# A change to a kernel

A Trainium2 kernel in raw Bass. Each change is traced through the code before it is run; then its result is given, and at the end why.

## The inputs

From the reference program:

~~~python
kernel_name = 'mk_adj_seq_d1_adj_r2_ac45ef'
_drawn_inputs = setup_inputs
def setup_inputs(seed: int=0):
    np.random.seed(seed)
    _w = jnp.asarray
    def _rec_inputs():
        import jax
        import jax.numpy as jnp
        _gk = jax.random.key(seed)
        x = -0.0005207 + 1.001 * jax.random.normal(jax.random.fold_in(_gk, 1), (8, 2048, 128), jnp.float32)
        _w = (1.0 + jnp.arange(2048, dtype=jnp.float32)) ** (-0.5)
        _w = _w / _w.mean()
        _pij = jnp.clip(0.000976562 * _w[:, None] * _w[None, :], 0.0, 1.0)
        _a = jax.random.uniform(jax.random.fold_in(_gk, 2), (8, 2048, 2048)) < _pij
        _a = jnp.logical_or(_a, jnp.eye(2048, dtype=bool))
        _af = _a.astype(jnp.float32)
        _af = _af * jax.random.uniform(jax.random.fold_in(_gk, 3), (8, 2048, 2048), jnp.float32, 0.05, 1)
        adj = _af
        return (x, adj)
    x, adj = _rec_inputs()
    def _L0_gnn_setup():
        import jax, jax.numpy as jnp
        import numpy as np
        ALPHA = 0.2
        key = jax.random.key(seed)
        ks = jax.random.split(key, 6)
        B, N, F_IN, F_OUT = (4, 2048, 128, 128)
        return {'input': jax.random.normal(ks[0], (B, N, F_IN), dtype=jnp.float32), 'adj': jax.random.uniform(ks[1], (B, N, N), dtype=jnp.float32), 'W': jax.random.normal(ks[2], (F_IN, F_OUT), dtype=jnp.float32) * (np.sqrt(2.0) / np.sqrt(F_IN)), 'a1': jax.random.normal(ks[3], (F_OUT, 1), dtype=jnp.float32) * 0.1, 'a2': jax.random.normal(ks[4], (F_OUT, 1), dtype=jnp.float32) * 0.1, 'bias': jax.random.normal(ks[5], (N, F_OUT), dtype=jnp.float32) * 0.02}
    _L0_gnn_all = _L0_gnn_setup()
    _L0_gnn_in = {k: v for k, v in _L0_gnn_all.items() if k in ('W', 'a1', 'a2', 'bias')}
    del _L0_gnn_all
    return {'x': x, 'adj': adj, 'L0_gnn_W': _L0_gnn_in['W'], 'L0_gnn_a1': _L0_gnn_in['a1'], 'L0_gnn_a2': _L0_gnn_in['a2'], 'L0_gnn_bias': _L0_gnn_in['bias']}
def setup_inputs(seed=0):
    import zlib
    import numpy as np
    out = dict(_drawn_inputs(seed))
    spreads = {}
    factors = {'L0_gnn_a1': 3.197, 'L0_gnn_a2': 2.793, 'L0_gnn_bias': 2.837}
    for name, (base, spread) in spreads.items():
        noise = np.random.default_rng([zlib.crc32(name.encode()), seed]).standard_normal(out[name].shape)
        drawn = base * np.exp(spread * noise) if base else spread * noise
        out[name] = jnp.asarray(drawn.astype(out[name].dtype))
    for name, factor in factors.items():
        out[name] = (out[name] * factor).astype(out[name].dtype)
    return out
~~~

## The kernel

This version passes the check below.

~~~python
from contextlib import ExitStack
import concourse.bass as bass
from concourse import mybir
ALU = mybir.AluOpType
ACT = mybir.ActivationFunctionType
AX_X = mybir.AxisListType.X
F32 = mybir.dt.float32
P = 128
CHUNK = 512
SLOPE = 0.2
NEG_BIG = -3.4028234663852886e38
AT_BANKS = 3
BLOCK_BUFS = 4
UNIT_COLS = 256
UNIT_BUFS = 4
def gat_kernel(
    nc: bass.Bass,
    x: bass.AP,
    adj: bass.AP,
    W: bass.AP,
    a1: bass.AP,
    a2: bass.AP,
    bias: bass.AP,
    out: bass.AP,
):
    B, N, F = x.shape
    O = W.shape[1]
    assert F == P and O == P and N % CHUNK == 0
    BLOCKS = N // P
    CHUNKS = N // CHUNK
    PER_CHUNK = CHUNK // P
    AT_PER_BATCH = BLOCKS * CHUNKS
    HCOLS = O + 2
    H_PER_BANK = CHUNK // HCOLS
    UNITS = N // UNIT_COLS
    PER_UNIT = UNIT_COLS // P
    assert UNITS % UNIT_BUFS == 0 and BLOCKS % BLOCK_BUFS == 0
    at_bank = [i % AT_BANKS for i in range(AT_PER_BATCH)]
    def chunk_before(i):
        j = i - 1
        while at_bank[j % AT_PER_BATCH] != at_bank[i]:
            j -= 1
        return j
    h_parts = [list(range(a, min(a + H_PER_BANK, BLOCKS))) for a in range(0, BLOCKS, H_PER_BANK)]
    NH = len(h_parts)
    O_PIECES = [(1 + q // 2, q % 2, "O", q) for q in range(CHUNKS)]
    X_PIECES = [(3 + q // 2, q % 2, "X", q) for q in range(CHUNKS)]
    H_PIECES = [(5 + q // 2, q % 2, "H", q) for q in range(NH)]
    F_PIECES = [(9 + q // 2, q % 2, "F", q) for q in range(CHUNKS)]
    NEXT_PIECES = X_PIECES + H_PIECES + F_PIECES
    PER_BODY = len(O_PIECES) + len(NEXT_PIECES)
    def pieces(first, last):
        found = ([] if first else O_PIECES) + ([] if last else NEXT_PIECES)
        return sorted(found)
    FIRST_PIECES = [(kind, part) for _, _, kind, part in NEXT_PIECES]
    FIRST_F = len(X_PIECES) + NH
    def drained_by(i, engine):
        return (i + 1 - engine) // 2
    def side_base(b):
        if isinstance(b, int) and b == 0:
            return 0
        if isinstance(b, int) and b == B:
            return PER_BODY * (b - 1)
        return PER_BODY * b - len(O_PIECES)
    HALVES = [slice(0, BLOCKS // 2), slice(BLOCKS // 2, BLOCKS)]
    adj_units = adj.rearrange("b (t p) (u c) -> b u p t c", p=P, c=UNIT_COLS)
    x_rows = x.rearrange("b (t p) f -> b p t f", p=P)
    out_rows = out.rearrange("b (t p) f -> b p t f", p=P)
    bias_rows = bias.rearrange("(t p) f -> p t f", p=P)
    with ExitStack() as ctx:
        def sb(name, shape):
            return ctx.enter_context(nc.sbuf_tensor(name, shape, F32))
        def psum(name, shape):
            return ctx.enter_context(nc.psum_tensor(name, shape, F32))
        def sem(name):
            return ctx.enter_context(nc.semaphore(name))
        adj_sb = sb("adj_sb", [P, UNIT_BUFS, BLOCKS, UNIT_COLS])
        block = sb("block", [P, BLOCK_BUFS, N])
        f1_all = sb("f1_all", [P, 2, N])
        h_all = sb("h_all", [P, 2, BLOCKS, HCOLS])
        f1_col = sb("f1_col", [P, BLOCKS])
        x_in = sb("x_in", [P, BLOCKS, F])
        xT = sb("xT", [P, N])
        x_bias = sb("x_bias", [P, 2, BLOCKS, F])
        bias_sb = sb("bias_sb", [P, BLOCKS, F])
        outT_sb = sb("outT_sb", [P, N])
        out_sb = sb("out_sb", [P, BLOCKS, O])
        hn = sb("hn", [P, 2, O])
        chunk_max = sb("chunk_max", [P, 2, CHUNKS])
        neg_max = sb("neg_max", [P, 2, 1])
        z_sum = sb("z_sum", [P, 2, 1])
        z_inv = sb("z_inv", [P, 2, 1])
        ident = sb("ident", [P, P])
        w_ext = sb("w_ext", [P, HCOLS])
        wT = sb("wT", [P, P])
        a12 = sb("a12", [P, 2])
        outT_ps = psum("outT_ps", [P, CHUNKS, CHUNK])
        at_ps = psum("at_ps", [P, AT_BANKS, CHUNK])
        side_ps = psum("side_ps", [P, CHUNK])
        weights_landed = sem("weights_landed")
        bias_landed = sem("bias_landed")
        x_landed = sem("x_landed")
        x_added = sem("x_added")
        adj_landed = [sem(f"adj_landed{i}") for i in range(UNIT_BUFS)]
        zeroed = sem("zeroed")
        ident_ready = sem("ident_ready")
        wT_made = sem("wT_made")
        wT_copied = sem("wT_copied")
        wa_made = sem("wa_made")
        w_ext_ready = sem("w_ext_ready")
        adj_transposed = sem("adj_transposed")
        t_done = sem("t_done")
        e_done = sem("e_done")
        s_done = sem("s_done")
        max_done = sem("max_done")
        exp_done = sem("exp_done")
        inv_done = sem("inv_done")
        hn_done = sem("hn_done")
        mm_done = sem("mm_done")
        outT_copied = sem("outT_copied")
        first_made = sem("first_made")
        first_drained = [sem("first_drained_act"), sem("first_drained_dve")]
        side_made = sem("side_made")
        side_drained = sem("side_drained")
        f1_copied = sem("f1_copied")
        out_stored = sem("out_stored")
        code = ctx.enter_context(nc.Block())
        def batches(eng, body):
            body(0, True, False)
            with eng.Fori(1, B - 1) as b:
                body(b, False, False)
            body(B - 1, False, True)
        def wait(eng, s, value):
            if not isinstance(value, int) or value > 0:
                eng.wait_ge(s, value)
        def parity(b):
            return b % 2
        def piece_copy(b, kind, part, bank):
            if kind == "X":
                return xT[:, part * CHUNK:(part + 1) * CHUNK], bank
            if kind == "H":
                rows = h_parts[part]
                return (h_all[:, parity(b), rows[0]:rows[-1] + 1, :],
                        bank[:, 0:len(rows) * HCOLS].rearrange("p (r c) -> p r c", c=HCOLS))
            return f1_all[:, parity(b), part * CHUNK:(part + 1) * CHUNK], bank
        def first_piece(i):
            kind, part = FIRST_PIECES[i]
            return piece_copy(0, kind, part, outT_ps[:, i % CHUNKS, :])
        @code.sync
        def _(sp):
            sp.dma_start(w_ext[:, 0:O], W).then_inc(weights_landed, 16)
            sp.dma_start(a12[:, 0:1], a1).then_inc(weights_landed, 16)
            sp.dma_start(a12[:, 1:2], a2).then_inc(weights_landed, 16)
            for half in HALVES:
                sp.dma_start(x_in[:, half], x_rows[0, :, half]).then_inc(x_landed, 16)
            def load_adj(b, m, wait_for):
                if wait_for is not None:
                    sp.wait_ge(adj_transposed, wait_for)
                sp.dma_start(adj_sb[:, m % UNIT_BUFS], adj_units[b, m]).then_inc(
                    adj_landed[m % UNIT_BUFS], 16)
            def load_x(b, x_pieces):
                if isinstance(b, int) and b == 1:
                    sp.wait_ge(first_made, x_pieces)
                else:
                    sp.wait_ge(side_made, x_pieces)
                sp.wait_ge(x_added, CHUNKS * b)
                for half in HALVES:
                    sp.dma_start(x_in[:, half], x_rows[b, :, half]).then_inc(x_landed, 16)
            def store_out(b):
                sp.wait_ge(side_drained, side_base(b + 1) + len(O_PIECES))
                sp.dma_start(out_rows[b], out_sb[:]).then_inc(out_stored, 16)
            per_unit = PER_UNIT * CHUNKS
            def load_batch(b, first, last):
                for m in range(UNITS):
                    count = b * UNITS + m - UNIT_BUFS + 1
                    if not first and m == 6:
                        store_out(b - 1)
                    load_adj(b, m, None if first and m < UNIT_BUFS else count * per_unit)
                    if first and m == 1:
                        for half in HALVES:
                            sp.dma_start(bias_sb[:, half], bias_rows[:, half]).then_inc(bias_landed, 16)
                    if first and m == 2:
                        load_x(1, len(X_PIECES))
                    if not first and not last and m == 0:
                        load_x(b + 1, side_base(b) - len(NEXT_PIECES) + len(X_PIECES))
            batches(sp, load_batch)
            for q in range(CHUNKS):
                sp.wait_ge(side_drained, side_base(B) + q + 1)
                rows = slice(q * PER_CHUNK, (q + 1) * PER_CHUNK)
                sp.dma_start(out_rows[B - 1, :, rows], out_sb[:, rows]).then_inc(out_stored, 16)
            sp.wait_ge(out_stored, 16 * (B - 1 + CHUNKS))
        @code.gpsimd
        def _(pool):
            pool.memset(ident[:], 0.0).then_inc(zeroed, 1)
            pool.wait_ge(zeroed, 1)
            pool.affine_select(out=ident[:], in_=ident[:], compare_op=ALU.not_equal, fill=1.0, base=0,
                               pattern=[[-1, P]], channel_multiplier=1).then_inc(ident_ready, 1)
            def add_bias(b, q):
                rows = slice(q * PER_CHUNK, (q + 1) * PER_CHUNK)
                pool.tensor_tensor(x_bias[:, parity(b), rows, :], x_in[:, rows, :], bias_sb[:, rows, :],
                                   ALU.add).then_inc(x_added, 1)
            def copy_f1(b, side_count):
                pool.wait_ge(side_drained, side_count)
                pool.tensor_copy(f1_col[:], h_all[:, parity(b), :, O]).then_inc(f1_copied, 1)
            for engine in range(2):
                pool.wait_ge(first_drained[engine], drained_by(FIRST_F, engine))
            pool.tensor_copy(f1_col[:], h_all[:, 0, :, O]).then_inc(f1_copied, 1)
            pool.wait_ge(bias_landed, 32)
            pool.wait_ge(x_landed, 32)
            for q in range(CHUNKS):
                add_bias(0, q)
            def body(b, first, last):
                for n in range(BLOCKS):
                    k = BLOCKS * b + n
                    if not last and n == 8:
                        copy_f1(b + 1, side_base(b) + sum(1 for p in pieces(first, last) if p[2] in "OXH"))
                    pool.wait_ge(inv_done, k + 1)
                    wait(pool, mm_done, CHUNKS * (k - 1))
                    pool.tensor_tensor(hn[:, n % 2, :], h_all[:, parity(b), n, 0:O],
                                       z_inv[:, n % 2, :].broadcast_to([P, O]), ALU.mult).then_inc(hn_done, 1)
                    if not last and n in (3, 4, 5, 6):
                        if n == 3:
                            pool.wait_ge(x_landed, 32 * (b + 2))
                            if not first:
                                pool.wait_ge(side_drained, side_base(b) + len(O_PIECES))
                        add_bias(b + 1, n - 3)
            batches(pool, body)
        @code.scalar
        def _(act):
            def drain(b, kind, part, count):
                act.wait_ge(side_made, count)
                act.copy(*piece_copy(b, kind, part, side_ps[:])).then_inc(side_drained, 1)
            def add_f(b, n, count):
                wait(act, mm_done, CHUNKS * (count - BLOCK_BUFS + 1))
                act.activation(block[:, n % BLOCK_BUFS, :], f1_all[:, parity(b), :], ACT.Identity,
                               bias=h_all[:, parity(b), n, O + 1:O + 2], scale=1.0).then_inc(t_done, 1)
            act.wait_ge(wT_made, 1)
            act.copy(wT[:], side_ps[:, 0:P]).then_inc(wT_copied, 1)
            act.wait_ge(wa_made, 1)
            act.copy(w_ext[:, O:HCOLS], side_ps[:, 0:2]).then_inc(w_ext_ready, 1)
            for i in range(0, len(FIRST_PIECES), 2):
                act.wait_ge(first_made, i + 1)
                act.copy(*first_piece(i)).then_inc(first_drained[0], 1)
            for engine in range(2):
                act.wait_ge(first_drained[engine], drained_by(len(FIRST_PIECES), engine))
            add_f(0, 0, 0)
            add_f(0, 1, 1)
            def body(b, first, last):
                todo = [(step, place, kind, part, i) for i, (step, place, kind, part)
                        in enumerate(pieces(first, last))]
                def side(step, place):
                    for s, p, kind, part, i in todo:
                        if (s, p) == (step, place) and kind != "O":
                            drain(b + 1, kind, part, side_base(b) + i + 1)
                for n in range(BLOCKS):
                    k = BLOCKS * b + n
                    side(n - 1, 1)
                    if n + 2 < BLOCKS:
                        add_f(b, n + 2, k + 2)
                    elif not last:
                        if n + 2 == BLOCKS:
                            act.wait_ge(side_drained, side_base(b) + len(todo))
                        add_f(b + 1, n + 2 - BLOCKS, k + 2)
                    act.wait_ge(max_done, k + 1)
                    wait(act, inv_done, k - 1)
                    E = block[:, n % BLOCK_BUFS, :]
                    act.activation(E, E, ACT.Exp, bias=neg_max[:, n % 2, :], scale=1.0,
                                   accum_out=z_sum[:, n % 2, :]).then_inc(exp_done, 1)
                    side(n, 0)
                    if n == 0 and not first:
                        copy_outT(b - 1)
            def copy_outT(b):
                for c in range(CHUNKS // 2):
                    act.wait_ge(mm_done, CHUNKS * (BLOCKS * b + BLOCKS - 1) + c + 1)
                    act.copy(outT_sb[:, c * CHUNK:(c + 1) * CHUNK], outT_ps[:, c, :]).then_inc(outT_copied, 1)
            batches(act, body)
            copy_outT(B - 1)
        @code.vector
        def _(dve):
            def leaky(n, count):
                dve.wait_ge(t_done, count + 1)
                t = block[:, n % BLOCK_BUFS, :]
                dve.scalar_tensor_tensor(out=t, in0=t, scalar=SLOPE, in1=t, op0=ALU.mult,
                                         op1=ALU.max).then_inc(e_done, 1)
            def add_residual(b, part, count):
                dve.wait_ge(side_made, count)
                wait(dve, out_stored, 16 * b)
                dve.wait_ge(x_added, CHUNKS * (b + 1))
                rows = slice(part * PER_CHUNK, (part + 1) * PER_CHUNK)
                dve.tensor_tensor(out_sb[:, rows, :], side_ps[:].rearrange("p (r o) -> p r o", o=O),
                                  x_bias[:, parity(b), rows, :], ALU.add).then_inc(side_drained, 1)
            def copy_outT(b):
                for c in range(CHUNKS // 2, CHUNKS):
                    dve.wait_ge(mm_done, CHUNKS * (BLOCKS * b + BLOCKS - 1) + c + 1)
                    dve.tensor_copy(outT_sb[:, c * CHUNK:(c + 1) * CHUNK], outT_ps[:, c, :]).then_inc(outT_copied, 1)
            def invert(n, count):
                dve.wait_ge(exp_done, count + 1)
                wait(dve, hn_done, count - 1)
                dve.reciprocal(z_inv[:, n % 2, :], z_sum[:, n % 2, :]).then_inc(inv_done, 1)
            counts = [dve.alloc_register(f"chunk_count{i}") for i in range(2)]
            dve.reg_mov(counts[0], AT_PER_BATCH + 1)
            for i in range(1, len(FIRST_PIECES), 2):
                dve.wait_ge(first_made, i + 1)
                dve.tensor_copy(*first_piece(i)).then_inc(first_drained[1], 1)
            leaky(0, 0)
            def body(b, first, last):
                todo = [(step, place, kind, part, i) for i, (step, place, kind, part)
                        in enumerate(pieces(first, last))]
                def side(step, place):
                    for s, p, kind, part, i in todo:
                        if (s, p) == (step, place) and kind == "O":
                            add_residual(b - 1, part, side_base(b) + i + 1)
                static = first or last
                for n in range(BLOCKS):
                    k = BLOCKS * b + n
                    dve.wait_ge(e_done, k + 1)
                    for c in range(CHUNKS):
                        at = n * CHUNKS + c
                        if static:
                            dve.wait_ge(adj_transposed, CHUNKS * k + c + 1)
                        else:
                            dve.wait_ge(adj_transposed, counts[at % 2])
                            dve.reg_add(counts[(at + 1) % 2], counts[at % 2], 1)
                        chunk = block[:, n % BLOCK_BUFS, c * CHUNK:(c + 1) * CHUNK]
                        dve.tensor_tensor_reduce(chunk, at_ps[:, at_bank[at], :], chunk, 1.0, NEG_BIG,
                                                 ALU.mult, ALU.max, chunk_max[:, n % 2, c:c + 1]
                                                 ).then_inc(s_done, 1)
                        if c == 0 and not (first and n == 0):
                            invert((n - 1) % BLOCKS, k - 1)
                    side(n - 1, 1)
                    dve.wait_ge(s_done, CHUNKS * (k + 1))
                    wait(dve, exp_done, k - 1)
                    dve.tensor_reduce(neg_max[:, n % 2, :], chunk_max[:, n % 2, :], AX_X, ALU.max,
                                      negate=True).then_inc(max_done, 1)
                    if not (last and n == BLOCKS - 1):
                        leaky((n + 1) % BLOCKS, k + 1)
                    if n == 0 and not first:
                        copy_outT(b - 1)
                    side(n, 0)
            batches(dve, body)
            invert(BLOCKS - 1, B * BLOCKS - 1)
            copy_outT(B - 1)
            for q in range(CHUNKS):
                add_residual(B - 1, q, side_base(B) + q + 1)
        @code.tensor
        def _(pe):
            def transpose_chunk(b, n, c):
                m, half = n // PER_UNIT, n % PER_UNIT
                at = n * CHUNKS + c
                if c == 0 and half == 0:
                    pe.wait_ge(adj_landed[m % UNIT_BUFS], 16 * (UNITS // UNIT_BUFS * b + m // UNIT_BUFS + 1))
                wait(pe, s_done, AT_PER_BATCH * b + chunk_before(at) + 1)
                for r in range(PER_CHUNK):
                    last = pe.transpose(at_ps[:, at_bank[at], r * P:(r + 1) * P],
                                        adj_sb[:, m % UNIT_BUFS, c * PER_CHUNK + r, half * P:(half + 1) * P],
                                        ident[:])
                last.then_inc(adj_transposed, 1)
            def multiply_chunk(b, n, c):
                count = BLOCKS * b + n
                if c == 0:
                    pe.wait_ge(hn_done, count + 1)
                if n == 0:
                    wait(pe, outT_copied, CHUNKS * b)
                pe.matmul(outT_ps[:, c, :], hn[:, n % 2, :], block[:, n % BLOCK_BUFS, c * CHUNK:(c + 1) * CHUNK],
                          start=(n == 0), stop=(n == BLOCKS - 1)).then_inc(mm_done, 1)
            def make_piece(b, kind, part, bank):
                if kind == "H":
                    for i, r in enumerate(h_parts[part]):
                        last = pe.matmul(bank[:, i * HCOLS:(i + 1) * HCOLS], xT[:, r * P:(r + 1) * P], w_ext[:],
                                         start=True, stop=True)
                    return last
                if part == 0:
                    if kind == "X":
                        pe.wait_ge(x_landed, 32 * (b + 1))
                    elif kind == "F":
                        pe.wait_ge(f1_copied, b + 1)
                    else:
                        pe.wait_ge(outT_copied, CHUNKS * (b + 1))
                for i in range(PER_CHUNK):
                    r = part * PER_CHUNK + i
                    rows = {"X": x_in[:, r, :], "F": f1_col[:, r:r + 1].broadcast_to([P, P]),
                            "O": outT_sb[:, r * P:(r + 1) * P]}[kind]
                    last = pe.transpose(bank[:, i * P:(i + 1) * P], rows, ident[:])
                return last
            def side_piece(b, kind, part, count):
                wait(pe, side_drained, count - 1)
                make_piece(b, kind, part, side_ps).then_inc(side_made, 1)
            pe.wait_ge(ident_ready, 1)
            pe.wait_ge(weights_landed, 48)
            pe.transpose(side_ps[:, 0:P], w_ext[:, 0:O], ident[:]).then_inc(wT_made, 1)
            pe.wait_ge(wT_copied, 1)
            pe.matmul(side_ps[:, 0:2], wT[:], a12[:], start=True, stop=True).then_inc(wa_made, 1)
            pe.wait_ge(w_ext_ready, 1)
            for i, (kind, part) in enumerate(FIRST_PIECES):
                if i >= CHUNKS:
                    pe.wait_ge(first_drained[i % 2], drained_by(i - CHUNKS + 1, i % 2))
                if (kind, part) == ("H", 0):
                    for engine in range(2):
                        pe.wait_ge(first_drained[engine], drained_by(i, engine))
                make_piece(0, kind, part, outT_ps[:, i % CHUNKS, :]).then_inc(first_made, 1)
            for c in range(AT_BANKS):
                transpose_chunk(0, 0, c)
            for engine in range(2):
                pe.wait_ge(first_drained[engine], drained_by(len(FIRST_PIECES), engine))
            def body(b, first, last):
                todo = [(step, place, kind, part, i) for i, (step, place, kind, part)
                        in enumerate(pieces(first, last))]
                def side(step, place):
                    for s, p, kind, part, i in todo:
                        if (s, p) == (step, place):
                            side_piece(b - 1 if kind == "O" else b + 1, kind, part, side_base(b) + i + 1)
                for n in range(BLOCKS):
                    transpose_chunk(b, n, CHUNKS - 1)
                    for c in range(CHUNKS):
                        if n > 0:
                            multiply_chunk(b, n - 1, c)
                        elif not first:
                            multiply_chunk(b - 1, BLOCKS - 1, c)
                        if c < CHUNKS - 1:
                            if n + 1 < BLOCKS:
                                transpose_chunk(b, n + 1, c)
                            elif not last:
                                transpose_chunk(b + 1, 0, c)
                        if c == 1:
                            side(n, 0)
                    side(n, 1)
            batches(pe, body)
            for c in range(CHUNKS):
                multiply_chunk(B - 1, BLOCKS - 1, c)
            for q in range(CHUNKS):
                side_piece(B - 1, "O", q, side_base(B) + q + 1)
_INS = ["x", "adj", "L0_gnn_W", "L0_gnn_a1", "L0_gnn_a2", "L0_gnn_bias"]
def kernel(**inputs):
    import numpy as _np
    import concourse.bacc as _bacc
    from concourse import mybir as _mybir
    from concourse.bass_utils import run_bass_kernel_spmd as _run
    nc = _bacc.Bacc("TRN2", target_bir_lowering=False, num_devices=1)
    arrays, args = {}, []
    for name in _INS:
        a = _np.ascontiguousarray(inputs[name])
        arrays[f"in_{name}_dram"] = a
        args.append(nc.dram_tensor(f"in_{name}_dram", a.shape, _mybir.dt.from_np(a.dtype), kind="ExternalInput").ap())
    args.append(nc.dram_tensor("out_0_dram", tuple(inputs["x"].shape), F32, kind="ExternalOutput").ap())
    gat_kernel(nc, *args)
    r = _run(nc, [arrays], core_ids=[0])
    return r.results[0]["out_0_dram"]
~~~

## The check

Each version is built for the chip and then run in the instruction-level simulator with its race detector on. The run must end, and the outputs must be finite and agree with the reference within bounds. A version can fail by a data race, a semaphore race, a deadlock, NaN or inf, wrong values, a read of memory that it has not written, or a refusal by the build. The simulator fills memory that was never written with NaN and refuses most reads of bytes that still belong to an earlier tile.

## Change 1, to the kernel above

~~~diff
--- before.py
+++ after.py
@@ -30,8 +30,6 @@
     CHUNKS = N // CHUNK
     PER_CHUNK = CHUNK // P
     AT_PER_BATCH = BLOCKS * CHUNKS
-    HCOLS = O + 2
-    H_PER_BANK = CHUNK // HCOLS
     UNITS = N // UNIT_COLS
     PER_UNIT = UNIT_COLS // P
     assert UNITS % UNIT_BUFS == 0 and BLOCKS % BLOCK_BUFS == 0
@@ -41,21 +39,15 @@
         while at_bank[j % AT_PER_BATCH] != at_bank[i]:
             j -= 1
         return j
-    h_parts = [list(range(a, min(a + H_PER_BANK, BLOCKS))) for a in range(0, BLOCKS, H_PER_BANK)]
-    NH = len(h_parts)
     O_PIECES = [(1 + q // 2, q % 2, "O", q) for q in range(CHUNKS)]
-    X_PIECES = [(3 + q // 2, q % 2, "X", q) for q in range(CHUNKS)]
-    H_PIECES = [(5 + q // 2, q % 2, "H", q) for q in range(NH)]
-    F_PIECES = [(9 + q // 2, q % 2, "F", q) for q in range(CHUNKS)]
-    NEXT_PIECES = X_PIECES + H_PIECES + F_PIECES
-    PER_BODY = len(O_PIECES) + len(NEXT_PIECES)
+    F_PIECES = [(11 + q // 2, q % 2, "F", q) for q in range(CHUNKS)]
+    FIRST_ADD = BLOCKS - 1 - CHUNKS
+    PER_BODY = len(O_PIECES) + len(F_PIECES)
+    DOTS = [(kind, q) for q in range(CHUNKS) for kind in range(2)]
+    assert len(DOTS) + 3 <= F_PIECES[0][0] and F_PIECES[-1][0] + 2 < BLOCKS
     def pieces(first, last):
-        found = ([] if first else O_PIECES) + ([] if last else NEXT_PIECES)
+        found = ([] if first else O_PIECES) + ([] if last else F_PIECES)
         return sorted(found)
-    FIRST_PIECES = [(kind, part) for _, _, kind, part in NEXT_PIECES]
-    FIRST_F = len(X_PIECES) + NH
-    def drained_by(i, engine):
-        return (i + 1 - engine) // 2
     def side_base(b):
         if isinstance(b, int) and b == 0:
             return 0
@@ -63,6 +55,8 @@
             return PER_BODY * (b - 1)
         return PER_BODY * b - len(O_PIECES)
     HALVES = [slice(0, BLOCKS // 2), slice(BLOCKS // 2, BLOCKS)]
+    def dots_before(b):
+        return BLOCKS + 2 * BLOCKS * b
     adj_units = adj.rearrange("b (t p) (u c) -> b u p t c", p=P, c=UNIT_COLS)
     x_rows = x.rearrange("b (t p) f -> b p t f", p=P)
     out_rows = out.rearrange("b (t p) f -> b p t f", p=P)
@@ -77,37 +71,41 @@
         adj_sb = sb("adj_sb", [P, UNIT_BUFS, BLOCKS, UNIT_COLS])
         block = sb("block", [P, BLOCK_BUFS, N])
         f1_all = sb("f1_all", [P, 2, N])
-        h_all = sb("h_all", [P, 2, BLOCKS, HCOLS])
-        f1_col = sb("f1_col", [P, BLOCKS])
-        x_in = sb("x_in", [P, BLOCKS, F])
-        xT = sb("xT", [P, N])
-        x_bias = sb("x_bias", [P, 2, BLOCKS, F])
+        f_new = sb("f_new", [P, 2, BLOCKS])
+        f2_all = sb("f2_all", [P, 2, BLOCKS])
+        x_in = sb("x_in", [P, 2, BLOCKS, F])
+        products = sb("products", [P, 2, BLOCKS, F])
         bias_sb = sb("bias_sb", [P, BLOCKS, F])
-        outT_sb = sb("outT_sb", [P, N])
+        yT_sb = sb("yT_sb", [P, N])
         out_sb = sb("out_sb", [P, BLOCKS, O])
-        hn = sb("hn", [P, 2, O])
+        xn = sb("xn", [P, 2, F])
         chunk_max = sb("chunk_max", [P, 2, CHUNKS])
         neg_max = sb("neg_max", [P, 2, 1])
         z_sum = sb("z_sum", [P, 2, 1])
         z_inv = sb("z_inv", [P, 2, 1])
         ident = sb("ident", [P, P])
-        w_ext = sb("w_ext", [P, HCOLS])
+        w_sb = sb("w_sb", [P, O])
+        wa_rows = sb("wa_rows", [P, 2, F])
         wT = sb("wT", [P, P])
         a12 = sb("a12", [P, 2])
-        outT_ps = psum("outT_ps", [P, CHUNKS, CHUNK])
+        yT_ps = psum("yT_ps", [P, CHUNKS, CHUNK])
         at_ps = psum("at_ps", [P, AT_BANKS, CHUNK])
         side_ps = psum("side_ps", [P, CHUNK])
         weights_landed = sem("weights_landed")
         bias_landed = sem("bias_landed")
         x_landed = sem("x_landed")
         x_added = sem("x_added")
+        multiplied = sem("multiplied")
+        dots_done = sem("dots_done")
+        first_f1 = sem("first_f1")
+        f2_copied = sem("f2_copied")
         adj_landed = [sem(f"adj_landed{i}") for i in range(UNIT_BUFS)]
         zeroed = sem("zeroed")
         ident_ready = sem("ident_ready")
         wT_made = sem("wT_made")
         wT_copied = sem("wT_copied")
         wa_made = sem("wa_made")
-        w_ext_ready = sem("w_ext_ready")
+        wa_ready = sem("wa_ready")
         adj_transposed = sem("adj_transposed")
         t_done = sem("t_done")
         e_done = sem("e_done")
@@ -115,14 +113,13 @@
         max_done = sem("max_done")
         exp_done = sem("exp_done")
         inv_done = sem("inv_done")
-        hn_done = sem("hn_done")
+        xn_done = sem("xn_done")
         mm_done = sem("mm_done")
-        outT_copied = sem("outT_copied")
+        yT_copied = sem("yT_copied")
         first_made = sem("first_made")
         first_drained = [sem("first_drained_act"), sem("first_drained_dve")]
         side_made = sem("side_made")
         side_drained = sem("side_drained")
-        f1_copied = sem("f1_copied")
         out_stored = sem("out_stored")
         code = ctx.enter_context(nc.Block())
         def batches(eng, body):
@@ -135,37 +132,30 @@
                 eng.wait_ge(s, value)
         def parity(b):
             return b % 2
-        def piece_copy(b, kind, part, bank):
-            if kind == "X":
-                return xT[:, part * CHUNK:(part + 1) * CHUNK], bank
-            if kind == "H":
-                rows = h_parts[part]
-                return (h_all[:, parity(b), rows[0]:rows[-1] + 1, :],
-                        bank[:, 0:len(rows) * HCOLS].rearrange("p (r c) -> p r c", c=HCOLS))
-            return f1_all[:, parity(b), part * CHUNK:(part + 1) * CHUNK], bank
-        def first_piece(i):
-            kind, part = FIRST_PIECES[i]
-            return piece_copy(0, kind, part, outT_ps[:, i % CHUNKS, :])
+        def first_piece(q):
+            return f1_all[:, 0, q * CHUNK:(q + 1) * CHUNK], yT_ps[:, q, :]
+        def quarter(q):
+            return slice(q * PER_CHUNK, (q + 1) * PER_CHUNK)
         @code.sync
         def _(sp):
-            sp.dma_start(w_ext[:, 0:O], W).then_inc(weights_landed, 16)
+            sp.dma_start(w_sb[:], W).then_inc(weights_landed, 16)
             sp.dma_start(a12[:, 0:1], a1).then_inc(weights_landed, 16)
             sp.dma_start(a12[:, 1:2], a2).then_inc(weights_landed, 16)
             for half in HALVES:
-                sp.dma_start(x_in[:, half], x_rows[0, :, half]).then_inc(x_landed, 16)
+                sp.dma_start(x_in[:, 0, half], x_rows[0, :, half]).then_inc(x_landed, 16)
             def load_adj(b, m, wait_for):
                 if wait_for is not None:
                     sp.wait_ge(adj_transposed, wait_for)
                 sp.dma_start(adj_sb[:, m % UNIT_BUFS], adj_units[b, m]).then_inc(
                     adj_landed[m % UNIT_BUFS], 16)
-            def load_x(b, x_pieces):
-                if isinstance(b, int) and b == 1:
-                    sp.wait_ge(first_made, x_pieces)
-                else:
-                    sp.wait_ge(side_made, x_pieces)
-                sp.wait_ge(x_added, CHUNKS * b)
-                for half in HALVES:
-                    sp.dma_start(x_in[:, half], x_rows[b, :, half]).then_inc(x_landed, 16)
+            def load_x(b, first):
+                halves = [(x_in[:, parity(b), half], x_rows[b, :, half]) for half in HALVES]
+                if not first:
+                    xn_count, added_count = BLOCKS * (b - 1), CHUNKS * (b - 1)
+                    sp.wait_ge(xn_done, xn_count)
+                    sp.wait_ge(x_added, added_count)
+                for buffer, rows in halves:
+                    sp.dma_start(buffer, rows).then_inc(x_landed, 16)
             def store_out(b):
                 sp.wait_ge(side_drained, side_base(b + 1) + len(O_PIECES))
                 sp.dma_start(out_rows[b], out_sb[:]).then_inc(out_stored, 16)
@@ -179,10 +169,8 @@
                     if first and m == 1:
                         for half in HALVES:
                             sp.dma_start(bias_sb[:, half], bias_rows[:, half]).then_inc(bias_landed, 16)
-                    if first and m == 2:
-                        load_x(1, len(X_PIECES))
-                    if not first and not last and m == 0:
-                        load_x(b + 1, side_base(b) - len(NEXT_PIECES) + len(X_PIECES))
+                    if not last and m == 2:
+                        load_x(b + 1, first)
             batches(sp, load_batch)
             for q in range(CHUNKS):
                 sp.wait_ge(side_drained, side_base(B) + q + 1)
@@ -195,54 +183,70 @@
             pool.wait_ge(zeroed, 1)
             pool.affine_select(out=ident[:], in_=ident[:], compare_op=ALU.not_equal, fill=1.0, base=0,
                                pattern=[[-1, P]], channel_multiplier=1).then_inc(ident_ready, 1)
+            def multiply(b, kind, q):
+                if (kind, q) == DOTS[0]:
+                    pool.wait_ge(x_landed, 32 * (b + 1))
+                wa = wa_rows[:, kind:kind + 1, :].broadcast_to([P, PER_CHUNK, F])
+                pool.tensor_tensor(products[:, kind, quarter(q), :], x_in[:, parity(b), quarter(q), :], wa,
+                                   ALU.mult).then_inc(multiplied, 1)
+            def copy_f2(b, dots):
+                pool.wait_ge(dots_done, dots)
+                pool.tensor_copy(f2_all[:, parity(b), :], f_new[:, 1, :]).then_inc(f2_copied, 1)
             def add_bias(b, q):
-                rows = slice(q * PER_CHUNK, (q + 1) * PER_CHUNK)
-                pool.tensor_tensor(x_bias[:, parity(b), rows, :], x_in[:, rows, :], bias_sb[:, rows, :],
-                                   ALU.add).then_inc(x_added, 1)
-            def copy_f1(b, side_count):
-                pool.wait_ge(side_drained, side_count)
-                pool.tensor_copy(f1_col[:], h_all[:, parity(b), :, O]).then_inc(f1_copied, 1)
-            for engine in range(2):
-                pool.wait_ge(first_drained[engine], drained_by(FIRST_F, engine))
-            pool.tensor_copy(f1_col[:], h_all[:, 0, :, O]).then_inc(f1_copied, 1)
+                pool.tensor_tensor(out_sb[:, quarter(q), :], x_in[:, parity(b), quarter(q), :],
+                                   bias_sb[:, quarter(q), :], ALU.add).then_inc(x_added, 1)
+            pool.wait_ge(wa_ready, 2)
+            pool.wait_ge(x_landed, 32)
+            for q in range(CHUNKS):
+                multiply(0, 1, q)
+            copy_f2(0, dots_before(0))
             pool.wait_ge(bias_landed, 32)
-            pool.wait_ge(x_landed, 32)
-            for q in range(CHUNKS):
-                add_bias(0, q)
             def body(b, first, last):
                 for n in range(BLOCKS):
                     k = BLOCKS * b + n
-                    if not last and n == 8:
-                        copy_f1(b + 1, side_base(b) + sum(1 for p in pieces(first, last) if p[2] in "OXH"))
+                    if n == FIRST_ADD:
+                        wait(pool, out_stored, 16 * b)
                     pool.wait_ge(inv_done, k + 1)
                     wait(pool, mm_done, CHUNKS * (k - 1))
-                    pool.tensor_tensor(hn[:, n % 2, :], h_all[:, parity(b), n, 0:O],
-                                       z_inv[:, n % 2, :].broadcast_to([P, O]), ALU.mult).then_inc(hn_done, 1)
-                    if not last and n in (3, 4, 5, 6):
-                        if n == 3:
-                            pool.wait_ge(x_landed, 32 * (b + 2))
-                            if not first:
-                                pool.wait_ge(side_drained, side_base(b) + len(O_PIECES))
-                        add_bias(b + 1, n - 3)
+                    pool.tensor_tensor(xn[:, n % 2, :], x_in[:, parity(b), n, :],
+                                       z_inv[:, n % 2, :].broadcast_to([P, F]), ALU.mult).then_inc(xn_done, 1)
+                    if not last:
+                        if 1 <= n <= len(DOTS):
+                            multiply(b + 1, *DOTS[n - 1])
+                        elif n == len(DOTS) + 2:
+                            copy_f2(b + 1, dots_before(b + 1))
+                    if FIRST_ADD <= n < FIRST_ADD + CHUNKS:
+                        add_bias(b, n - FIRST_ADD)
             batches(pool, body)
         @code.scalar
         def _(act):
-            def drain(b, kind, part, count):
+            def spread_f1(b, part, count):
                 act.wait_ge(side_made, count)
-                act.copy(*piece_copy(b, kind, part, side_ps[:])).then_inc(side_drained, 1)
+                act.copy(f1_all[:, parity(b), part * CHUNK:(part + 1) * CHUNK], side_ps[:]
+                         ).then_inc(side_drained, 1)
+            def sum_dots(kind, q, count):
+                act.wait_ge(multiplied, count)
+                for r in range(q * PER_CHUNK, (q + 1) * PER_CHUNK):
+                    product = products[:, kind, r, :]
+                    act.activation(product, product, ACT.Identity, bias=0.0, scale=1.0,
+                                   accum_out=f_new[:, kind, r:r + 1]).then_inc(dots_done, 1)
             def add_f(b, n, count):
                 wait(act, mm_done, CHUNKS * (count - BLOCK_BUFS + 1))
                 act.activation(block[:, n % BLOCK_BUFS, :], f1_all[:, parity(b), :], ACT.Identity,
-                               bias=h_all[:, parity(b), n, O + 1:O + 2], scale=1.0).then_inc(t_done, 1)
+                               bias=f2_all[:, parity(b), n:n + 1], scale=1.0).then_inc(t_done, 1)
             act.wait_ge(wT_made, 1)
             act.copy(wT[:], side_ps[:, 0:P]).then_inc(wT_copied, 1)
-            act.wait_ge(wa_made, 1)
-            act.copy(w_ext[:, O:HCOLS], side_ps[:, 0:2]).then_inc(w_ext_ready, 1)
-            for i in range(0, len(FIRST_PIECES), 2):
-                act.wait_ge(first_made, i + 1)
-                act.copy(*first_piece(i)).then_inc(first_drained[0], 1)
+            for kind in range(2):
+                act.wait_ge(wa_made, kind + 1)
+                act.copy(wa_rows[:, kind, :], side_ps[:, kind * F:(kind + 1) * F]).then_inc(wa_ready, 1)
+            for q in range(CHUNKS):
+                sum_dots(1, q, q + 1)
+            for q in range(0, CHUNKS, 2):
+                act.wait_ge(first_made, q + 1)
+                act.copy(*first_piece(q)).then_inc(first_drained[0], 1)
             for engine in range(2):
-                act.wait_ge(first_drained[engine], drained_by(len(FIRST_PIECES), engine))
+                act.wait_ge(first_drained[engine], CHUNKS // 2)
+            act.wait_ge(f2_copied, 1)
             add_f(0, 0, 0)
             add_f(0, 1, 1)
             def body(b, first, last):
@@ -250,8 +254,8 @@
                         in enumerate(pieces(first, last))]
                 def side(step, place):
                     for s, p, kind, part, i in todo:
-                        if (s, p) == (step, place) and kind != "O":
-                            drain(b + 1, kind, part, side_base(b) + i + 1)
+                        if (s, p) == (step, place) and kind == "F":
+                            spread_f1(b + 1, part, side_base(b) + i + 1)
                 for n in range(BLOCKS):
                     k = BLOCKS * b + n
                     side(n - 1, 1)
@@ -260,6 +264,7 @@
                     elif not last:
                         if n + 2 == BLOCKS:
                             act.wait_ge(side_drained, side_base(b) + len(todo))
+                            act.wait_ge(f2_copied, b + 2)
                         add_f(b + 1, n + 2 - BLOCKS, k + 2)
                     act.wait_ge(max_done, k + 1)
                     wait(act, inv_done, k - 1)
@@ -267,14 +272,16 @@
                     act.activation(E, E, ACT.Exp, bias=neg_max[:, n % 2, :], scale=1.0,
                                    accum_out=z_sum[:, n % 2, :]).then_inc(exp_done, 1)
                     side(n, 0)
+                    if not last and 2 <= n < 2 + len(DOTS):
+                        sum_dots(*DOTS[n - 2], CHUNKS + len(DOTS) * b + n - 1)
                     if n == 0 and not first:
-                        copy_outT(b - 1)
-            def copy_outT(b):
+                        copy_yT(b - 1)
+            def copy_yT(b):
                 for c in range(CHUNKS // 2):
                     act.wait_ge(mm_done, CHUNKS * (BLOCKS * b + BLOCKS - 1) + c + 1)
-                    act.copy(outT_sb[:, c * CHUNK:(c + 1) * CHUNK], outT_ps[:, c, :]).then_inc(outT_copied, 1)
+                    act.copy(yT_sb[:, c * CHUNK:(c + 1) * CHUNK], yT_ps[:, c, :]).then_inc(yT_copied, 1)
             batches(act, body)
-            copy_outT(B - 1)
+            copy_yT(B - 1)
         @code.vector
         def _(dve):
             def leaky(n, count):
@@ -284,24 +291,28 @@
                                          op1=ALU.max).then_inc(e_done, 1)
             def add_residual(b, part, count):
                 dve.wait_ge(side_made, count)
-                wait(dve, out_stored, 16 * b)
-                dve.wait_ge(x_added, CHUNKS * (b + 1))
-                rows = slice(part * PER_CHUNK, (part + 1) * PER_CHUNK)
-                dve.tensor_tensor(out_sb[:, rows, :], side_ps[:].rearrange("p (r o) -> p r o", o=O),
-                                  x_bias[:, parity(b), rows, :], ALU.add).then_inc(side_drained, 1)
-            def copy_outT(b):
+                dve.wait_ge(x_added, CHUNKS * b + part + 1)
+                rows = out_sb[:, quarter(part), :]
+                dve.tensor_tensor(rows, side_ps[:].rearrange("p (r o) -> p r o", o=O), rows, ALU.add
+                                  ).then_inc(side_drained, 1)
+            def copy_yT(b):
                 for c in range(CHUNKS // 2, CHUNKS):
                     dve.wait_ge(mm_done, CHUNKS * (BLOCKS * b + BLOCKS - 1) + c + 1)
-                    dve.tensor_copy(outT_sb[:, c * CHUNK:(c + 1) * CHUNK], outT_ps[:, c, :]).then_inc(outT_copied, 1)
+                    dve.tensor_copy(yT_sb[:, c * CHUNK:(c + 1) * CHUNK], yT_ps[:, c, :]).then_inc(yT_copied, 1)
             def invert(n, count):
                 dve.wait_ge(exp_done, count + 1)
-                wait(dve, hn_done, count - 1)
+                wait(dve, xn_done, count - 1)
                 dve.reciprocal(z_inv[:, n % 2, :], z_sum[:, n % 2, :]).then_inc(inv_done, 1)
             counts = [dve.alloc_register(f"chunk_count{i}") for i in range(2)]
             dve.reg_mov(counts[0], AT_PER_BATCH + 1)
-            for i in range(1, len(FIRST_PIECES), 2):
-                dve.wait_ge(first_made, i + 1)
-                dve.tensor_copy(*first_piece(i)).then_inc(first_drained[1], 1)
+            dve.wait_ge(wa_ready, 1)
+            dve.wait_ge(x_landed, 32)
+            for r in range(BLOCKS):
+                dve.tensor_tensor_reduce(products[:, 0, r, :], x_in[:, 0, r, :], wa_rows[:, 0, :], 1.0, 0.0,
+                                         ALU.mult, ALU.add, f_new[:, 0, r:r + 1]).then_inc(first_f1, 1)
+            for q in range(1, CHUNKS, 2):
+                dve.wait_ge(first_made, q + 1)
+                dve.tensor_copy(*first_piece(q)).then_inc(first_drained[1], 1)
             leaky(0, 0)
             def body(b, first, last):
                 todo = [(step, place, kind, part, i) for i, (step, place, kind, part)
@@ -335,11 +346,11 @@
                     if not (last and n == BLOCKS - 1):
                         leaky((n + 1) % BLOCKS, k + 1)
                     if n == 0 and not first:
-                        copy_outT(b - 1)
+                        copy_yT(b - 1)
                     side(n, 0)
             batches(dve, body)
             invert(BLOCKS - 1, B * BLOCKS - 1)
-            copy_outT(B - 1)
+            copy_yT(B - 1)
             for q in range(CHUNKS):
                 add_residual(B - 1, q, side_base(B) + q + 1)
         @code.tensor
@@ -358,50 +369,46 @@
             def multiply_chunk(b, n, c):
                 count = BLOCKS * b + n
                 if c == 0:
-                    pe.wait_ge(hn_done, count + 1)
+                    pe.wait_ge(xn_done, count + 1)
                 if n == 0:
-                    wait(pe, outT_copied, CHUNKS * b)
-                pe.matmul(outT_ps[:, c, :], hn[:, n % 2, :], block[:, n % BLOCK_BUFS, c * CHUNK:(c + 1) * CHUNK],
+                    wait(pe, yT_copied, CHUNKS * b)
+                pe.matmul(yT_ps[:, c, :], xn[:, n % 2, :], block[:, n % BLOCK_BUFS, c * CHUNK:(c + 1) * CHUNK],
                           start=(n == 0), stop=(n == BLOCKS - 1)).then_inc(mm_done, 1)
-            def make_piece(b, kind, part, bank):
-                if kind == "H":
-                    for i, r in enumerate(h_parts[part]):
-                        last = pe.matmul(bank[:, i * HCOLS:(i + 1) * HCOLS], xT[:, r * P:(r + 1) * P], w_ext[:],
-                                         start=True, stop=True)
-                    return last
-                if part == 0:
-                    if kind == "X":
-                        pe.wait_ge(x_landed, 32 * (b + 1))
-                    elif kind == "F":
-                        pe.wait_ge(f1_copied, b + 1)
-                    else:
-                        pe.wait_ge(outT_copied, CHUNKS * (b + 1))
+            def spread(part, bank):
                 for i in range(PER_CHUNK):
                     r = part * PER_CHUNK + i
-                    rows = {"X": x_in[:, r, :], "F": f1_col[:, r:r + 1].broadcast_to([P, P]),
-                            "O": outT_sb[:, r * P:(r + 1) * P]}[kind]
-                    last = pe.transpose(bank[:, i * P:(i + 1) * P], rows, ident[:])
+                    last = pe.transpose(bank[:, i * P:(i + 1) * P], f_new[:, 0, r:r + 1].broadcast_to([P, P]),
+                                        ident[:])
                 return last
             def side_piece(b, kind, part, count):
                 wait(pe, side_drained, count - 1)
-                make_piece(b, kind, part, side_ps).then_inc(side_made, 1)
+                if kind == "F":
+                    if part == 0:
+                        pe.wait_ge(dots_done, dots_before(b))
+                    spread(part, side_ps).then_inc(side_made, 1)
+                else:
+                    if part == 0:
+                        pe.wait_ge(yT_copied, CHUNKS * (b + 1))
+                    for i in range(PER_CHUNK):
+                        r = part * PER_CHUNK + i
+                        last = pe.matmul(side_ps[:, i * P:(i + 1) * P], yT_sb[:, r * P:(r + 1) * P], w_sb[:],
+                                         start=True, stop=True)
+                    last.then_inc(side_made, 1)
             pe.wait_ge(ident_ready, 1)
             pe.wait_ge(weights_landed, 48)
-            pe.transpose(side_ps[:, 0:P], w_ext[:, 0:O], ident[:]).then_inc(wT_made, 1)
+            pe.transpose(side_ps[:, 0:P], w_sb[:], ident[:]).then_inc(wT_made, 1)
             pe.wait_ge(wT_copied, 1)
-            pe.matmul(side_ps[:, 0:2], wT[:], a12[:], start=True, stop=True).then_inc(wa_made, 1)
-            pe.wait_ge(w_ext_ready, 1)
-            for i, (kind, part) in enumerate(FIRST_PIECES):
-                if i >= CHUNKS:
-                    pe.wait_ge(first_drained[i % 2], drained_by(i - CHUNKS + 1, i % 2))
-                if (kind, part) == ("H", 0):
-                    for engine in range(2):
-                        pe.wait_ge(first_drained[engine], drained_by(i, engine))
-                make_piece(0, kind, part, outT_ps[:, i % CHUNKS, :]).then_inc(first_made, 1)
+            for kind in range(2):
+                pe.matmul(side_ps[:, kind * F:(kind + 1) * F], a12[:, kind:kind + 1].broadcast_to([P, P]), wT[:],
+                          start=True, stop=True).then_inc(wa_made, 1)
+            for q in range(CHUNKS):
+                pe.wait_ge(first_f1, PER_CHUNK * (q + 1))
+                spread(q, yT_ps[:, q, :]).then_inc(first_made, 1)
             for c in range(AT_BANKS):
                 transpose_chunk(0, 0, c)
             for engine in range(2):
-                pe.wait_ge(first_drained[engine], drained_by(len(FIRST_PIECES), engine))
+                pe.wait_ge(first_drained[engine], CHUNKS // 2)
+            pe.wait_ge(wa_ready, 2)
             def body(b, first, last):
                 todo = [(step, place, kind, part, i) for i, (step, place, kind, part)
                         in enumerate(pieces(first, last))]
~~~

### Trace

1. Hunks in order.
- Constants: X and H pieces go. `F_PIECES` sit at steps 11, 12, `FIRST_ADD` = 11, `PER_BODY` = 8, `DOTS` has 8 pairs, `dots_before(b)` = 16 + 32b.
- Buffers: new `f_new`, `f2_all`, `products`, `wa_rows`, `w_sb`, `xn`, `yT_sb`, `yT_ps`. `x_in` gets two parities and `x_bias` goes.
- Semaphores: new `multiplied`, `dots_done`, `first_f1`, `f2_copied`, `wa_ready`. `hn_done` and `outT_copied` are renamed.
- Sync: `load_x` waits on `xn_done` and `x_added`, at m == 2.
- Pool: `multiply`, `copy_f2`, and `add_bias` now writing `out_sb` behind `out_stored`.
- Act: `spread_f1`, `sum_dots`, two copies from `side_ps` into `wa_rows`.
- Vector: `add_residual` works in place on `out_sb`, without its `out_stored` wait. A prologue forms f1 of batch 0.
- Tensor: two prologue matmuls into `side_ps`, `spread`, and O pieces as matmuls with `w_sb`.

2. Prologue on `side_ps`, which is `[P, 512]` fp32, 2 KiB a partition, one bank. The transpose into columns 0:128 raises `wT_made`, Act copies it and raises `wT_copied`, and the tensor engine waits `wT_copied >= 1`. That pair is ordered, as before.

3. The tensor engine then runs `for kind in range(2): pe.matmul(side_ps[:, kind * F:(kind + 1) * F], ...).then_inc(wa_made, 1)`.
- kind 0 writes columns 0:128 on 128 partitions and sets `wa_made` = 1.
- kind 1 writes columns 128:256 and sets `wa_made` = 2. No wait stands between the two matmuls.
- Act runs `act.wait_ge(wa_made, kind + 1)` and then `act.copy(wa_rows[:, kind, :], side_ps[:, kind * F:(kind + 1) * F])`. For kind 0 the wait is for 1, and the copy reads columns 0:128.

Is the kind 0 copy ordered against the kind 1 matmul? The copy needs only the first matmul complete. The second matmul waits neither on `wa_ready` nor on anything Act does after its copy into `wT`. The only `pe.wait_ge(wa_ready, 2)` comes after the spreads and the three first transposes. So a ScalarE read and a TensorE write of the same bank, on all four quadrants, have no order between them.

4. Do the disjoint columns save it? The Trainium skill, "PSUM — Partial Sum Buffer", states that two engines on one bank and quadrant collide even at different addresses, that the hardware does not arbitrate, and that guards must go by bank and quadrant. The old code had one matmul into `side_ps[:, 0:2]` and one copy after it, so it never had this pair. The bytes differ, so the fault is a bank conflict and not a byte overlap. The missing order holds on every schedule, although the physical overlap is short, because the second matmul follows the first directly.

5. Accumulation bits. Both matmuls use `start=True, stop=True`. The second clears the bits of the bank but not the data, and nothing accumulates, so columns 0:128 keep their values. The same holds for the four O matmuls. The broadcast stationary operand `a12[:, kind:kind + 1].broadcast_to([P, P])` is a step-0 SBUF read in fp32. Whether the build accepts that for a matmul, the Trainium skill does not say. Its value is out[m, f] = sum over o of a[o]·W[f, o], which is W·a on every partition, as needed.

6. First pieces. Vector waits `wa_ready >= 1` and `x_landed >= 32` and writes `f_new[:, 0, r]`. `spread(q, yT_ps[:, q, :])` waits `first_f1 >= 4(q+1)`. Each q has its own bank, drained after `first_made >= q+1`. The body starts after both `first_drained` reach 2, so the first `start=True` matmul into `yT_ps` is covered.

7. Counts of `multiplied` and `dots_done`. The prologue gives 4 and 16. In body b, Pool at step n (1..8) raises `multiplied` to 4 + 8b + n. Act at step n' = n+1 waits 4 + 8b + n' − 1, the same number: 5 for b = 0, n' = 2, and 60 for b = 6, n' = 9. Each body adds 32 dots, so `dots_before(b + 1)` = 48 for b = 0 agrees. `copy_f2` at n = 10 and the F piece at step 11 both wait for that total, which Act reaches at its step 9 without needing either. No cycle arises here.

8. Reuse of `products` and `f_new`.
- Pool's `multiply(1, 0, 0)` overwrites what Vector wrote in the prologue. It follows `inv_done >= 2`, raised by a later Vector instruction that depends on the tensor engine having seen `first_f1` = 16.
- Later overwrites follow Pool's own wait on `dots_done` in the previous `copy_f2`.
- Act's writes to `f_new[:, 0]` in body b+1 follow its `side_drained` wait at n = 14, which implies the spreads finished.
- Its writes to `f_new[:, 1]` follow `f2_copied >= b + 2`.
- `f2_all[:, parity(b+1)]` is rewritten at Pool step 10, after `inv_done` of block 10 of batch b, long after the `add_f` reads of batch b−1.

9. `x_in`. `load_x(b + 1, first)` for b = 1 waits `xn_done >= 16` and `x_added >= 4`, all reads of batch 0 in parity 0. The `multiply` reads of that parity precede the `dots_done` wait in Pool's order. Can loads of two batches mix on `x_landed`? The batch 1 load has no wait of its own and follows batch 0's on the same queue, with waits at 32 on Vector and Pool. At m = 2 of the first batch `load_adj` has `wait_for` None, so nothing holds it back, where the old code waited on `first_made` and `x_added`. Four DMAs can be in flight on one semaphore. The Trainium skill, "DMA: Bandwidth & Descriptors", states that completion is not FIFO per issuing engine and that later increments can fill the count. So `x_landed >= 32` can be met by increments of batch 1: a semaphore race.

10. `out_sb`. Pool at n = 11 waits `out_stored >= 16b`. The store of b−1 is issued at m = 6 after `side_drained >= 8b − 4 + 4`, the O pieces of steps 1 and 2, and before adj unit 6, so it does not depend on step 11. `add_residual` waits `x_added >= 4b + part + 1`. In the tail, `side_base(8)` = 56 = body 7's base 52 plus 4, which agrees. Space: adj 64 KiB, block 32, f1 16, x 16, products 16, three of 8, about 171 KiB, well inside the limit.

11. Weighing. Two faults stand. The bank conflict of step 3 lacks an order on every schedule, but involves disjoint bytes and needs only the small weight loads, so it comes early. The shared `x_landed` of step 9 is also built into the code: the batch 1 loads are issued within the first few Sync instructions, unordered with the three waits at 32. That race shows when a batch 1 increment lands or the wait at 32 is passed, which needs 1 MiB of x, with batch 1 queued behind three 2 MiB adj units and the bias. The `side_ps` pair needs only W, a1, a2 and `ident`, and Vector's and Pool's waits at 32 come after `wa_ready`. The bank conflict should therefore be met first, with the semaphore race next if a conflict on disjoint columns is not flagged.

Verdict before the run: it fails with a data race (chance of passing: 6 in 100).

### Result

The version failed with a data race.

~~~text
PsumBankConflict: PSUM bank conflict (core 0): Activation READ(side_ps) and the earlier PE WRITE(side_ps) both use PSUM bank 7, partitions 0-31, and nothing orders them: the earlier instruction is PE instruction #3 and engine Activation is only synchronized with PE instructions through #2.
Prior Instruction I-2331 :  PE Matmult out=[dt.float32@side_ps_set+128:[[512, 128], [1, 128]]] in=[dt.float32@wT_set:[[128, 128], [1, 128]], dt.float32@a12_set+1:[[2, 128], [0, 128]]] start_tensor_calc=True stop_tensor_calc=True tile_size=(128, 128) tile_position=(0, 0)  update:S[wa_made]++1
Current Instruction I-641 : ACT TensorCopy wait:S[wa_made]>=1 out=[dt.float32@wa_rows_set:[[256, 128], [1, 128]]] in=[dt.float32@side_ps_set:[[512, 128], [1, 128]]]  update:S[wa_ready]++1
~~~

## Trying a fix

Step 3 found this fault: Act's kind 0 copy waits for `wa_made` of 1, so it is ordered only through PE instruction #2, while instruction #3 writes `side_ps` columns 128:256, the same bank 7. Act must await both matmuls. Step 9's `x_landed` race needs batch 0 landed before batch 1 is issued.

~~~diff
--- before.py
+++ after.py
@@ -151,4 +151,6 @@
             def load_x(b, first):
                 halves = [(x_in[:, parity(b), half], x_rows[b, :, half]) for half in HALVES]
+                if first:
+                    sp.wait_ge(x_landed, 32)
                 if not first:
                     xn_count, added_count = BLOCKS * (b - 1), CHUNKS * (b - 1)
@@ -238,5 +240,5 @@
             act.copy(wT[:], side_ps[:, 0:P]).then_inc(wT_copied, 1)
             for kind in range(2):
-                act.wait_ge(wa_made, kind + 1)
+                act.wait_ge(wa_made, 2)
                 act.copy(wa_rows[:, kind, :], side_ps[:, kind * F:(kind + 1) * F]).then_inc(wa_ready, 1)
             for q in range(CHUNKS):
~~~

Both copies now follow both matmuls, and the tensor engine still waits for `wa_ready` of 2 before it writes `side_ps` again. Sync issues batch 1 only after the 32 increments of batch 0, whose loads wait for nothing, so no cycle arises. Later loads follow `xn_done`, behind Pool's wait on the previous `x_landed` total. The `dots_done`, `f2_copied` and `out_stored` counts agree on recount. The remaining risk is a build refusal or a fault that the early stop hid. Chance of passing: 83 in 100.

The patched version passed the check.

The run confirms that Act's two copies behind `wa_made` of 2 clear the conflict, and that the added wait on `x_landed` builds and ends; the patched version was not run on a chip. It cures the fault. Given up are the overlap of the kind 0 copy with the kind 1 matmul, and that of batch 1's x load, with the Sync loads queued after it, with batch 0's. No run tested the `x_landed` hunk alone. That it is needed rests on the code: without it nothing orders batch 1's increments after the waits at 32 on Vector and Pool, or after batch 0's increments.

## Why change 1 failed

The rule is from the Trainium skill, "PSUM — Partial Sum Buffer": two engines on one bank and quadrant need an order even at disjoint columns. Before the change one matmul and one copy, ordered by `wa_made`, were all that touched the bank at this point.

A chip is exposed too: by the skill page an overlap raises `PSUM_COLLISION` (status 1004) and can give the reader wrong data, here `wa_rows`; whether the two overlap in time was not run.

The trace in hindsight. Steps 3 and 4 decided it, by naming the pair of the message and the bank-and-quadrant rule. One false count, in step 11: "the three waits at 32". There are two on `x_landed`, one on Vector and one on Pool; the wait in `multiply` fires only for `DOTS[0]` = (0, 0), first at 64.

Settled: the build accepts the step-0 `a12` operand left open in step 5 (`[[2, 128], [0, 128]]` in I-2331), and the check does flag disjoint columns of one bank, the doubt in step 11. Step 9's semaphore race was not reached in the failing run; the patched version adds a wait that closes it, and whether the check would have flagged it alone was not run.

To carry over. When a change has the tensor engine write several results into one PSUM tile and another engine drain them one by one, check that each drain is ordered against every write to that bank in the quadrants it reads, not only the write of its own columns. If the results move to separate banks, check that the next writer of those banks waits for the drains.
